# A change to a kernel

A Trainium2 kernel in raw Bass. Each change is traced through the code before it is run; then its result is given, and at the end why.

## The inputs

From the reference program:

~~~python
kernel_name = 'mk_seq_postln_d1_jaxref_r8_b17c87'
_drawn_inputs = setup_inputs
def setup_inputs(seed: int=0):
    np.random.seed(seed)
    _w = jnp.asarray
    def _L0_attn_setup():
        import jax, jax.numpy as jnp
        import numpy as np
        B, N, D = (8, 128, 512)
        H = 8
        HEAD_DIM = D // H
        E = HEAD_DIM // H
        key = jax.random.key(seed)
        ks = jax.random.split(key, 7)
        s = 0.02
        return {'x': jax.random.normal(ks[0], (B, N, D), dtype=jnp.float32), 'Wqk_w': jax.random.normal(ks[1], (2 * HEAD_DIM, D), dtype=jnp.float32) * s, 'Wqk_b': jnp.zeros((2 * HEAD_DIM,), dtype=jnp.float32), 'Wv_w': jax.random.normal(ks[2], (HEAD_DIM, D), dtype=jnp.float32) * s, 'Wv_b': jnp.zeros((HEAD_DIM,), dtype=jnp.float32), 'Wo_w': jax.random.normal(ks[3], (D, HEAD_DIM), dtype=jnp.float32) * s, 'Wo_b': jnp.zeros((D,), dtype=jnp.float32)}
    _L0_attn_in = _L0_attn_setup()
    def _L0_ffn_setup():
        import jax, jax.numpy as jnp
        import numpy as np
        H = 512
        I = 1792
        G = 128
        def dequant(q, s, g=G):
            O, In = q.shape
            return (q.reshape(O, In // g, g).astype(s.dtype) * s[:, :, None]).reshape(O, In)
        key = jax.random.key(seed)
        ks = jax.random.split(key, 7)
        x = jax.random.normal(ks[0], (2, 256, H), dtype=jnp.float32)
        def mk_qlinear(kq, ksc, out_d, in_d):
            q = jax.random.randint(kq, (out_d, in_d), -8, 8, dtype=jnp.int32)
            s = jax.random.uniform(ksc, (out_d, in_d // G), dtype=jnp.float32, minval=0.005, maxval=0.02)
            return (q, s)
        gate_q, gate_s = mk_qlinear(ks[1], ks[2], I, H)
        up_q, up_s = mk_qlinear(ks[3], ks[4], I, H)
        down_q, down_s = mk_qlinear(ks[5], ks[6], H, I)
        return {'x': x, 'gate_q': gate_q, 'gate_s': gate_s, 'up_q': up_q, 'up_s': up_s, 'down_q': down_q, 'down_s': down_s}
    _L0_ffn_in = _L0_ffn_setup()
    _d = {'L0_attn_x': _L0_attn_in['x'], 'L0_attn_Wqk_w': _L0_attn_in['Wqk_w'], 'L0_attn_Wqk_b': _L0_attn_in['Wqk_b'], 'L0_attn_Wv_w': _L0_attn_in['Wv_w'], 'L0_attn_Wv_b': _L0_attn_in['Wv_b'], 'L0_attn_Wo_w': _L0_attn_in['Wo_w'], 'L0_attn_Wo_b': _L0_attn_in['Wo_b'], 'L0_ffn_gate_q': _L0_ffn_in['gate_q'], 'L0_ffn_gate_s': _L0_ffn_in['gate_s'], 'L0_ffn_up_q': _L0_ffn_in['up_q'], 'L0_ffn_up_s': _L0_ffn_in['up_s'], 'L0_ffn_down_q': _L0_ffn_in['down_q'], 'L0_ffn_down_s': _L0_ffn_in['down_s']}
    _x0 = _d['L0_attn_x']
    _d['L0_attn_x'] = jax.random.normal(jax.random.fold_in(jax.random.key(seed), 1), (2, 1024, 512), dtype=_x0.dtype)
    del _x0
    return _d
def setup_inputs(seed=0):
    import zlib
    import numpy as np
    out = dict(_drawn_inputs(seed))
    spreads = {'L0_attn_Wqk_b': (0.0, 0.8), 'L0_attn_Wv_b': (0.0, 0.8), 'L0_attn_Wo_b': (0.0, 0.1)}
    factors = {'L0_attn_Wqk_w': 8.0, 'L0_attn_Wv_w': 8.0, 'L0_attn_Wo_w': 8.0}
    for name, (base, spread) in spreads.items():
        noise = np.random.default_rng([zlib.crc32(name.encode()), seed]).standard_normal(out[name].shape)
        drawn = base * np.exp(spread * noise) if base else spread * noise
        out[name] = jnp.asarray(drawn.astype(out[name].dtype))
    for name, factor in factors.items():
        out[name] = (out[name] * factor).astype(out[name].dtype)
    return out
~~~

## The kernel

This version passes the check below. Parts that the changes do not touch are left out, as marked.

~~~python
from contextlib import ExitStack
import numpy as np
import concourse.bass as bass
from concourse import mybir
ALU = mybir.AluOpType
ACT = mybir.ActivationFunctionType
F32 = mybir.dt.float32
F16 = mybir.dt.float16
BF16 = mybir.dt.bfloat16
I32 = mybir.dt.int32
AX = mybir.AxisListType
P = 128
B, N, D = 2, 1024, 512
T = B * N
H, E = 8, 8
HD = H * E
I = 1792
C = D // P
G = I // P
TB = 512
NB = T // TB
BT = TB // P
KT = N // P
SLOTS = 12
KR = SLOTS * E
MROW = 9 * E
VC = 32
HG = 4
NG = H // HG
STEPS = NG * KT
ALL = NB * STEPS
FG = HG * BT * 2
FIRST = NB * NG * FG
AHEAD = FG + 14
TILES = NB * G
LAG = 6
NM = LAG + 2
EPS = 1e-5
MINUS_ONES = float(np.array([0xBF80BF80], np.uint32).view(np.float32)[0])
def build(nc, x, xT, wqkT, bqk, wvT, bv, woT, gq, gs, uq, us, dq, ds, out):
    ctx = ExitStack()
    with ctx:
        def sb(name, shape, dt):
            return ctx.enter_context(nc.sbuf_tensor(name, shape, dt))
        def sem(name):
            return ctx.enter_context(nc.semaphore(name))
        stack = [sb(f"stack{b}", [P, 2, H * N], BF16) for b in range(B)]
        ks = [stack[b][0:KR, 0, :].rearrange("p (h n) -> p h n", h=H) for b in range(B)]
        qs = [stack[b][0:KR, 1, :].rearrange("p (k h n) -> p k h n", k=N // TB, h=H) for b in range(B)]
        wd = stack[0][:, 0, 0:G * D].bitcast(F16).rearrange("p (g n) -> p g n", g=G)
        yacc = stack[0][:, 1, :].bitcast(F32).rearrange("p (b c n) -> p b c n", b=2, c=C)
        mparts = stack[1][:, 0, 0:2 * NM * TB].bitcast(F16).rearrange("p (s k n) -> p s k n", s=2, k=NM)
        arena = sb("arena", [P, NB, C * TB], F32)
        xt = [arena[:, k, :].rearrange("p (c n) -> p c n", c=C) for k in range(2)]
        vst = [arena[:, 2 + b, :].rearrange("p (k h v) -> p k h v", k=KT, h=H) for b in range(B)]
        x1t = [arena[:, k, :].bitcast(F16).rearrange("p (s c n) -> p s c n", s=2, c=C) for k in range(NB)]
# ... lines 57 to 77 left out
        us_s = sb("us_s", [P, G, C], F32)
        ds_s = sb("ds_s", [P, C, G], F32)
        ident = sb("ident", [P, P], F32)
        mhalf = sb("mhalf", [P, BT], F32)
        warm = sb("warm", [P, 1], F32)
        avt = sb("avt", [P, 2, TB], F32)
        att = sb("att", [P, BT, KR], F32)
        attT = sb("attT", [KR, TB], F32)
        rec = sb("rec", [P, BT, HG], F32)
        mxh = sb("mxh", [P, 2, HG * BT, 2], F32)
        mx = sb("mx", [P, 2, HG * BT], F32)
        mres = sb("mres", [HG * BT, 2, P], F32)
        mp = sb("mp", [HG * BT, 2, 3, P], BF16)
        st = sb("st", [P, BT, 6], F32)
        mv = sb("mv", [P, BT, 2], F32)
        veps = sb("veps", [P, BT], F32)
        rstd = sb("rstd", [P, BT], F32)
        ps = ctx.enter_context(nc.psum_tensor("ps", [P, 8, TB], F32))
        bank = [ps[:, k, :] for k in range(8)]
        AVB, GUB = 6, 4
        RING, TAIL_RING = (4, 5, 7), (0, 1, 2)
        s_xt = [[sem(f"xt_loaded{k}_{c}") for c in range(C)] for k in range(2)]
        s_wqk = sem("qk_weights_loaded")
        s_bqk = sem("qk_bias_loaded")
        s_wv = sem("v_weights_loaded")
        s_wo = sem("out_weights_loaded")
        s_x = [sem(f"x_loaded{b}") for b in range(B)]
        s_gu = sem("gate_up_loaded")
        s_sc = sem("ffn_scales_loaded")
        s_dq = sem("down_q_loaded")
        s_id = sem("identity_ready")
        s_fill = sem("stack_rows_filled")
        s_zero = sem("v_zeroed")
        s_const = sem("constants_set")
        s_proj = sem("projection_full")
        s_projr = sem("projection_read")
        s_vt = sem("v_transposed")
        s_vc = sem("v_placed")
        s_split = sem("qk_residual_ready")
        s_parts = sem("qk_parts_ready")
        s_stk = [sem(f"k_and_q_block0_stacked{b}") for b in range(B)]
# ... lines 119 to 150 left out
        s_tf = sem("results_turned")
        s_tr = sem("results_added")
        s_res = sem("result_ready")
        s_out = sem("output_stored")
        block = ctx.enter_context(nc.Block())
        def ring_at(n):
            first = [("first", AHEAD + 4 * n + j, 0) for j in range(4) if AHEAD + 4 * n + j < FIRST]
            other = []
            f, r = divmod(n + 3, KT)
            if r == 0 and f < NB * NG:
                other.append(("M", f, 0))
            f, r = divmod(n - 9, KT)
            if r == 0 and 0 <= f:
                other.append(("avT", f, 0))
            u, r = divmod(n - STEPS, STEPS)
            if 0 <= u < NB - 1:
                if r == 2:
                    other.append(("attT", u, 0))
                if r in WO_AT:
                    other.append(("wo", u, WO_AT.index(r)))
                if r in X1T_AT:
                    other.append(("x1T", u, X1T_AT.index(r)))
            return first[0:2] + other + first[2:4]
        WO_AT, X1T_AT = (4, 6, 7, 8), (12, 13, 14, 15)
        before = [("first", n, 0) for n in range(AHEAD)]
        before.insert(FG + 5, ("M", 0, 0))
        tail = [("avT", NB * NG - 1, 0), ("attT", NB - 1, 0)] + [("wo", NB - 1, k) for k in range(BT)] \
            + [None, None, None] + [("x1T", NB - 1, c) for c in range(C)]
        def tail_at(t, half):
            i = 2 * t + half
            return [tail[i]] if i < len(tail) and tail[i] else []
        ring_order = before + [use for n in range(ALL) for use in ring_at(n)]
        BEFORE_TAIL = len(ring_order)
        ring_order = ring_order + [use for use in tail if use]
        ring_index = {use: i for i, use in enumerate(ring_order)}
        def ring_bank(*use):
            i = ring_index[use]
            return bank[RING[i % 3] if i < BEFORE_TAIL else TAIL_RING[i % 3]]
        def ring_count(*use):
            return ring_index[use] + 1
        def reader(use):
            return "act" if use[0] in ("attT", "x1T") else "dve"
        read_counts = []
        for i, use in enumerate(ring_order):
            read_counts.append(1 + sum(reader(other) == reader(use) for other in ring_order[:i]))
        def wait_read(engine, *use):
            engine.wait_ge(s_rr[reader(use)], read_counts[ring_index[use]])
        def wait_ring_read(engine, end):
            for name in ("dve", "act"):
                engine.wait_ge(s_rr[name], sum(reader(use) == name for use in ring_order[:end]))
        def k_slot(engine, b, i, j, done):
            r = (3 * i + j) * E
            engine.dma_start(ks[b][r:r + E, :, :], part[j][HD:2 * HD, :]).then_inc(done, 16)
        def q_slot(engine, b, i, j, block, done):
            r = (3 * i + j) * E
            engine.dma_start(qs[b][r:r + E, block, :, :], part[i][0:HD, block * TB:(block + 1) * TB])\
                  .then_inc(done, 16)
        def down_reader(t, c):
            return "act" if c == 3 or (c == 2 and t % 2) else "dve"
        downs = [(t, c) for t in range(TILES) for c in range(C)]
        down_counts, counted = {}, {"dve": 0, "act": 0, "pool": 0}
        for t, c in downs:
            counted[down_reader(t, c)] += 1
            down_counts[t, c] = counted[down_reader(t, c)]
            if down_reader(t, c) == "act" and t % G:
                counted["pool"] += 1
                down_counts[t, c, "pool"] = counted["pool"]
        def wait_down_read(engine, t, c):
            engine.wait_ge(s_dr[down_reader(t, c)], down_counts[t, c])
        def wait_down_added(engine, t, c):
            if (t, c, "pool") in down_counts:
                engine.wait_ge(s_ya, down_counts[t, c, "pool"])
            else:
                wait_down_read(engine, t, c)
        def turn_at(t):
            blk, i = divmod(t, G)
            return (blk - 1, i - LAG) if 1 <= blk < NB and LAG <= i < LAG + BT else None
        @block.sync
        def _(sp):
            def load_xt(b):
                for k in range(2):
                    if b == 0 and k == 0:
                        sp.dma_start(wqk_s[:], wqkT).then_inc(s_wqk, 16)
                    for c in range(C):
                        q0 = (2 * b + k) * TB
                        sp.dma_start(xt[k][:, c, :], xT[c, :, q0:q0 + TB]).then_inc(s_xt[k][c], 16)
                    if b == 0 and k == 0:
                        sp.dma_start(bqk_s[:], bqk).then_inc(s_bqk, 16)
            load_xt(0)
# ... lines 240 to 256 left out
            def max_rows(f):
                u, g = divmod(f, NG)
                sp.wait_ge(s_mrow, f + 1)
                sp.wait_ge(s_rf, ring_count("first", (f + 1) * FG - 1, 0))
                b, k = divmod(u, N // TB)
                for i in range(3):
                    dst = qs[b][MROW + i:MROW + i + 1, k, g * HG:(g + 1) * HG, :]
                    sp.dma_start(dst, mp[:, f % 2, i, :]).then_inc(s_mld[g], 16)
# ... lines 265 to 278 left out
            for blk in range(NB - 1):
                sp.wait_ge(s_res, BT * (blk + 1))
                sp.dma_start(out[blk * BT:(blk + 1) * BT].rearrange("t p n -> p t n"),
                             x1[:, blk * BT:(blk + 1) * BT, :]).then_inc(s_out, 16)
            for t in range(T // P - BT, T // P):
                sp.wait_ge(s_res, t + 1)
                sp.dma_start(out[t], x1[:, t, :]).then_inc(s_out, 16)
            sp.wait_ge(s_out, 16 * (NB - 1 + BT))
        @block.gpsimd
        def _(pool):
# ... lines 289 to 293 left out
            def fill(b):
                for k, value in enumerate((MINUS_ONES, 0.0)):
                    if 2 * b + k:
                        pool.wait_ge(s_fill, 2 * b + k)
                    nc.gpsimd.memset(stack[b][64:96, k, :].bitcast(F32), value).then_inc(s_fill, 1)
            fill(0)
            def inverse(n, tiles=slice(0, BT)):
                pool.wait_ge(s_st, n + 1)
                nc.gpsimd.tensor_scalar(veps[:, tiles], mv[:, tiles, 1], EPS, None, ALU.add).then_inc(s_ve, 1)
                pool.wait_ge(s_ve, n + 1)
                nc.gpsimd.tensor_tensor(rstd[:, tiles], veps[:, tiles], mhalf[:, tiles], ALU.pow).then_inc(s_rstd, 1)
# ... lines 305 to 332 left out
            for i in range(3):
                for j in range(3):
                    q_slot(pool, 1, i, j, 1, s_stq[1])
            def x1_low(u, c):
                pool.wait_ge(s_hi, u * C + c + 1)
                wait_read(pool, "x1T", u, c)
                nc.gpsimd.tensor_tensor(x1t[u][:, 1, c, :], x32[:, c, :], x1t[u][:, 0, c, :], ALU.subtract)\
                  .then_inc(s_lo, 1)
            for u in range(NB - 1):
                inverse(u)
                for c in range(C):
                    x1_low(u, c)
                if u == 0:
                    pool.wait_ge(s_scf, 2 * ALL // B)
# ... lines 347 to 349 left out
            def inner_low(t):
                pool.wait_ge(s_mh, t + 1)
                if t:
                    pool.wait_ge(s_ml, t)
                if t >= NM:
                    pool.wait_ge(s_df, C * (t - NM + 1))
                nc.gpsimd.tensor_tensor(mparts[:, 1, t % NM, :], sg[t % 2], mparts[:, 0, t % NM, :],
                                        ALU.subtract).then_inc(s_ml, 1)
            def sums(t):
                for acc, half, summed, done in ((ag, bg, s_gsum, 3), (au, bu, s_usum, 4)):
                    pool.wait_ge(s_gud, 4 * t + done)
                    nc.gpsimd.tensor_tensor(acc[t % 2], acc[t % 2], half[t % 2], ALU.add).then_inc(summed, 1)
            def add_down(t):
                for c in range(C):
                    if (t, c, "pool") in down_counts:
                        wait_down_read(pool, t, c)
                        wait_down_added(pool, t - 1, c)
                        y = yacc[:, (t // G) % 2, c, :]
                        nc.gpsimd.tensor_tensor(y, yscaled[:, down_counts[t, c, "pool"] % 2, :], y, ALU.add)\
                            .then_inc(s_ya, 1)
            for t in range(TILES + LAG + 1):
                blk, i = divmod(t, G)
                if t == 3:
                    inverse(NB - 1)
                if t > LAG:
                    add_down(t - LAG - 1)
                if 1 <= t <= TILES:
                    inner_low(t - 1)
                if t < TILES:
                    sums(t)
                for half in range(2):
                    for use in tail_at(t, half):
                        if use[0] == "x1T":
                            x1_low(*use[1:])
                if 1 <= blk < NB and i == G - 1:
                    inverse(NB + blk - 1)
            for k in range(BT):
                inverse(2 * NB - 1 + k, slice(k, k + 1))
        @block.scalar
        def _(act):
            def project(b):
                for k in range(2):
                    act.wait_ge(s_proj, 3 * b + k + 1)
                    if b and k == 0:
                        act.wait_ge(s_parts, 6)
                    nc.scalar.activation(qkf[:, k * TB:(k + 1) * TB], bank[k], ACT.Identity, bias=bqk_s[:])\
                      .then_inc(s_projr, 1)
                act.wait_ge(s_proj, 3 * b + 3)
                if b:
                    act.wait_ge(s_vt, b)
                else:
                    act.wait_ge(s_wv, 32)
                nc.scalar.activation(vtmp, bank[2], ACT.Identity, bias=bv_s[:]).then_inc(s_projr, 1)
            def exps(n):
                for pair in range(2):
                    pi = 2 * n + pair
                    act.wait_ge(s_scf, pi + 1)
                    if n >= 2:
                        act.wait_ge(s_av, n - 1)
                    nc.scalar.activation(pbuf[:, pi % 4, :].rearrange("p (a n) -> p a n", a=2),
                                         ps[:, 2 * (pi % 2):2 * (pi % 2) + 2, :], ACT.Exp).then_inc(s_exp, 1)
            def av_out(f):
                act.wait_ge(s_av, (f + 1) * KT)
                if f >= 2:
                    act.wait_ge(s_rf, ring_count("avT", f - 2, 0))
                nc.scalar.activation(avt[:, f % 2, :], bank[AVB], ACT.Copy).then_inc(s_ave, 1)
            def x1_high(u, c):
                act.wait_ge(s_rf, ring_count("x1T", u, c))
                if u == 2:
                    act.wait_ge(s_av, 2 * STEPS)
                nc.scalar.activation(x1t[u][:, 0, c, :], ring_bank("x1T", u, c), ACT.Copy).then_inc(s_hi, 1)
                if u:
                    act.wait_ge(s_lo, C * (u - 1) + c + 1)
                nc.scalar.activation(x32[:, c, :], ring_bank("x1T", u, c), ACT.Copy).then_inc(s_rr["act"], 1)
            def att_out(u):
                act.wait_ge(s_rf, ring_count("attT", u, 0))
                nc.scalar.activation(attT[:], ring_bank("attT", u, 0)[0:KR, :], ACT.Copy).then_inc(s_rr["act"], 1)
            def ring_use(kind, u, k):
                if kind == "x1T":
                    x1_high(u, k)
                if kind == "attT":
                    att_out(u)
            act.wait_ge(s_const, 1)
# ... lines 433 to 436 left out
            for n in range(ALL):
                exps(n)
                if n and n % KT == 0:
                    av_out(n // KT - 1)
                for use in ring_at(n):
                    ring_use(*use)
            av_out(NB * NG - 1)
            def silu(t):
                act.wait_ge(s_gsum, t + 1)
                if t >= 2:
                    act.wait_ge(s_ml, t - 1)
                nc.scalar.activation(sg[t % 2], ag[t % 2], ACT.Silu).then_inc(s_silu, 1)
            def inner_high(t):
                act.wait_ge(s_mul, t + 1)
                if t >= NM:
                    act.wait_ge(s_df, C * (t - NM + 1))
                nc.scalar.activation(mparts[:, 0, t % NM, :], sg[t % 2], ACT.Copy).then_inc(s_mh, 1)
            def down_out(t):
                blk, i = divmod(t, G)
                for c in range(C):
                    if down_reader(t, c) != "act":
                        continue
                    act.wait_ge(s_df, C * t + c + 1)
                    if i == 0:
                        dst = yacc[:, blk % 2, c, :]
                        if blk >= 2:
                            act.wait_ge(s_tf, BT * (blk - 1))
                    else:
                        n = down_counts[t, c, "pool"]
                        dst = yscaled[:, n % 2, :]
                        if n > 2:
                            act.wait_ge(s_ya, n - 2)
                    nc.scalar.activation(dst, bank[c], ACT.Copy, scale=ds_s[:, c, i:i + 1]).then_inc(s_dr["act"], 1)
            act.wait_ge(s_sc, 48)
            act.wait_ge(s_av, ALL)
            def scale_group(t, c):
                i = t % G
                for n, (dst, scl) in enumerate((((ag, bg)[c // 2], gs_s), ((au, bu)[c // 2], us_s))):
                    act.wait_ge(s_guf, 8 * t + 2 * c + n + 1)
                    if t >= 2:
                        act.wait_ge(((s_silu, s_mul), (s_gsum, s_usum))[c // 2][n], t - 1)
                    nc.scalar.activation(dst[t % 2], bank[GUB + n], ACT.Copy, scale=scl[:, i, c:c + 1])\
                      .then_inc(s_a0, 1)
            for t in range(TILES + LAG):
                if t < TILES:
                    scale_group(t, 0)
                for use in tail_at(t, 0):
                    ring_use(*use)
                if 1 <= t <= TILES:
                    silu(t - 1)
                if t < TILES:
                    scale_group(t, 2)
                if 1 <= t <= TILES:
                    inner_high(t - 1)
                for use in tail_at(t, 1):
                    ring_use(*use)
                if t >= LAG:
                    down_out(t - LAG)
        @block.tensor
        def _(pe):
            def projections(b):
                def qk(k, c):
                    pe.wait_ge(s_xt[k][c], 16 * (b + 1))
                    if b and c == 0:
                        pe.wait_ge(s_projr, 3 * b)
                    mm = nc.tensor.matmul(bank[k], wqk_s[:, c, :], xt[k][:, c, :], start=(c == 0), stop=(c == C - 1))
                    if c == C - 1:
                        mm.then_inc(s_proj, 1)
                def v(c):
                    for k in range(2):
                        mm = nc.tensor.matmul(bank[2][k * HD:(k + 1) * HD, :], wv_s[:, c, :], xt[k][:, c, :],
                                              start=(c == 0), stop=(c == C - 1))
                    if c == C - 1:
                        mm.then_inc(s_proj, 1)
                def vt():
                    pe.wait_ge(s_projr, 3 * (b + 1))
                    if b:
                        pe.wait_ge(s_vc, 2 * b)
                    else:
                        pe.wait_ge(s_id, 2)
                    for t in range(BT):
                        mm = nc.tensor.transpose(bank[3][:, t * P:(t + 1) * P], vtmp[:, t * P:(t + 1) * P], ident[:])
                    mm.then_inc(s_vt, 1)
                return [(qk, k, c) for k in range(2) for c in range(C)] + [(v, c) for c in range(C)] + [(vt,)]
            def first_pass(n):
                u, r = divmod(n, H * BT * 2)
                h, r = divmod(r, BT * 2)
                qt, half = divmod(r, 2)
                b, k = divmod(u, N // TB)
                if n == 0:
                    pe.wait_ge(s_stk[0], 16 * 12)
                    pe.wait_ge(s_stp, 16 * 6)
                elif n % (4 * FG) == 0:
                    pe.wait_ge(s_stk[b], 16 * 18)
                elif n % (2 * FG) == 0:
                    pe.wait_ge(s_stq[b], 16 * 9)
                nc.tensor.matmul(ring_bank("first", n, 0), qs[b][:, k, h, qt * P:(qt + 1) * P],
                                 ks[b][:, h, half * TB:(half + 1) * TB], start=True, stop=True).then_inc(s_rf, 1)
            def ring_use(kind, u, k):
                if ring_index[kind, u, k] >= 3:
                    wait_read(pe, *ring_order[ring_index[kind, u, k] - 3])
                if (kind, u, k) == tail[0]:
                    pe.wait_ge(s_exp, 2 * ALL)
                dst = ring_bank(kind, u, k)
                if kind == "first":
                    first_pass(u)
                    return
                if kind == "M":
                    pe.wait_ge(s_mxc, u + 1)
                    mm = nc.tensor.transpose(dst[0:HG * BT, 0:P], mx[:, u % 2, :], ident[:])
                elif kind == "avT":
                    pe.wait_ge(s_ave, u + 1)
                    for t in range(BT):
                        mm = nc.tensor.transpose(dst[:, t * P:(t + 1) * P], avt[:, u % 2, t * P:(t + 1) * P], ident[:])
                elif kind == "attT":
                    wait_read(pe, "avT", NG * u + 1, 0)
                    for t in range(BT):
                        mm = nc.tensor.transpose(dst[0:KR, t * P:(t + 1) * P], att[:, t, :], ident[:])
                elif kind == "wo":
                    if k == 0:
                        pe.wait_ge(s_wo, 16)
                        wait_read(pe, "attT", u, 0)
                    mm = nc.tensor.matmul(dst, attT[:, k * P:(k + 1) * P], wo_s[:], start=True, stop=True)
                else:
                    pe.wait_ge(s_x1, u + 1)
                    for t in range(BT):
                        mm = nc.tensor.transpose(dst[:, t * P:(t + 1) * P], x1[:, u * BT + t, k * P:(k + 1) * P],
                                                 ident[:])
                mm.then_inc(s_rf, 1)
            def scores(n, pair):
# ... lines 567 to 569 left out
                pi = 2 * n + pair
                if kt == 0 and pair == 0:
                    pe.wait_ge(s_mld[g], 16 * 3 * (u + 1))
                if pi >= 2:
# ... lines 574 to 576 left out
                for j in range(2):
                    h = g * HG + 2 * pair + j
                    mm = nc.tensor.matmul(bank[2 * (pi % 2) + j], ks[b][:, h, kt * P:(kt + 1) * P],
                                          qs[b][:, k, h, :], start=True, stop=True)
                mm.then_inc(s_scf, 1)
            def av(n):
# ... lines 583 to 586 left out
                if n == 0:
                    pe.wait_ge(s_vc, 2 * B)
                if kt == 0 and n:
                    pe.wait_ge(s_ave, n // KT)
                for j in range(HG):
                    mm = nc.tensor.matmul(bank[AVB][j * VC:(j + 1) * VC, :], vst[b][:, kt, g * HG + j, :],
                                          pbuf[:, (2 * n + j // 2) % 4, (j % 2) * TB:(j % 2 + 1) * TB],
                                          start=(kt == 0), stop=(kt == KT - 1))
                mm.then_inc(s_av, 1)
            def piece(p):
                p[0](*p[1:])
# ... lines 598 to 603 left out
            for n, use in enumerate(before):
                ring_use(*use)
                if n >= 8 and n % 2 and later:
                    piece(later.pop(0))
            for n in range(ALL):
                uses = ring_at(n)
                late = 2 if len(uses) >= 4 else 0
                scores(n, 0)
                for use in uses[0:1]:
                    ring_use(*use)
                scores(n, 1)
                for use in uses[1:len(uses) - late]:
                    ring_use(*use)
                if n:
                    av(n - 1)
                for use in uses[max(1, len(uses) - late):]:
                    ring_use(*use)
            av(ALL - 1)
            def down(t, c):
                i = t % G
                if c == 0:
                    pe.wait_ge(s_ml, t + 1)
                if t == 0 and c == 0:
                    pe.wait_ge(s_dq, 32)
                    wait_ring_read(pe, len(ring_order))
                if t:
                    wait_down_read(pe, t - 1, c)
                turns = sum(turn_at(k) is not None for k in range(t + LAG))
                if c == 0 and turns:
                    pe.wait_ge(s_tr, turns)
                for a in range(2):
                    mm = nc.tensor.matmul(bank[c], wd[:, i, c * P:(c + 1) * P], mparts[:, a, t % NM, :],
                                          start=(a == 0), stop=(a == 1))
                mm.then_inc(s_df, 1)
            def turn(blk, k, dst):
                for c in range(C):
                    wait_down_added(pe, blk * G + G - 1, c)
                    mm = nc.tensor.transpose(dst[:, c * P:(c + 1) * P], yacc[:, blk % 2, c, k * P:(k + 1) * P], ident[:])
                mm.then_inc(s_tf, 1)
            pe.wait_ge(s_gu, 16 * 2 * C)
            wait_ring_read(pe, BEFORE_TAIL)
            for t in range(TILES + LAG):
                blk, i = divmod(t, G)
                if t < TILES and i == 0:
                    pe.wait_ge(s_hi, C * (blk + 1))
                    pe.wait_ge(s_lo, C * (blk + 1))
                for j in range(8):
                    if t < TILES:
                        c, n = divmod(j, 2)
                        w = (wg, wu)[n]
                        if j >= 4 or t:
                            pe.wait_ge((s_a0, s_gud)[c % 2], 4 * t + 2 * (c // 2) + n - 1)
                        elif j == AVB - GUB:
                            pe.wait_ge(s_ave, NB * NG)
                        for a in range(2):
                            mm = nc.tensor.matmul(bank[GUB + j % 4], w[:, c, i * P:(i + 1) * P], x1t[blk][:, a, c, :],
                                                  start=(a == 0), stop=(a == 1))
                        mm.then_inc(s_guf, 1)
                        if j in (2, 6):
                            for use in tail_at(t, j // 4):
                                ring_use(*use)
                    if t >= LAG and j in (3, 7):
                        down(t - LAG, j // 2 - 1)
                        down(t - LAG, j // 2)
                if turn_at(t):
                    wait_down_read(pe, t - LAG, 0)
                    turn(*turn_at(t), bank[0])
            for k in range(BT):
                wait_down_read(pe, TILES - 1, k)
                turn(NB - 1, k, bank[k])
        @block.vector
        def _(dve):
            nc.vector.memset(mhalf[:], -0.5).then_inc(s_const, 1)
            nc.vector.memset(att[:], 0.0).then_inc(s_zero, 1)
            nc.vector.memset(arena[:, 2:4, :], 0.0).then_inc(s_zero, 1)
            dve.wait_ge(s_zero, 2)
            nc.vector.memset(att[:, :, HD:HD + 1], 1.0)
            for b in range(B):
                nc.vector.memset(vst[b][:, :, :, E:E + 1], float(HD) ** 0.5)
            def split(k):
                cols = slice(k * TB, (k + 1) * TB)
                dve.wait_ge(s_projr, k + 1)
                nc.vector.tensor_copy(part[0][:, cols], qkf[:, cols]).then_inc(s_parts, 1)
                dve.wait_ge(s_parts, 3 * k + 1)
                nc.vector.tensor_tensor(res1[:, cols], qkf[:, cols], part[0][:, cols], ALU.subtract)\
                  .then_inc(s_split, 1)
                dve.wait_ge(s_split, k + 1)
                nc.vector.tensor_copy(part[1][:, cols], res1[:, cols]).then_inc(s_parts, 1)
                dve.wait_ge(s_parts, 3 * k + 2)
                nc.vector.tensor_tensor(part[2][:, cols], res1[:, cols], part[1][:, cols], ALU.subtract)\
                  .then_inc(s_parts, 1)
            def place_v(b):
                dve.wait_ge(s_vt, b + 1)
                for k in range(2):
                    src = bank[3].rearrange("p (t k h e) -> p t k h e", t=BT, k=2, h=H)[:, :, k, :, :]
                    nc.vector.tensor_copy(vst[b][:, k * BT:(k + 1) * BT, :, 0:E], src).then_inc(s_vc, 1)
            def reduce(n):
                f, r = divmod(n, HG * BT * 2)
                qh, half = divmod(r, 2)
                dve.wait_ge(s_rf, ring_count("first", n, 0))
                nc.vector.tensor_reduce(mxh[:, f % 2, qh, half:half + 1], ring_bank("first", n, 0), AX.X, ALU.max)\
                  .then_inc(s_rr["dve"], 1)
            def combine(f):
                wait_read(dve, "first", (f + 1) * FG - 1, 0)
                if f >= 2:
                    dve.wait_ge(s_rf, ring_count("M", f - 2, 0))
                nc.vector.tensor_tensor(mx[:, f % 2, :], mxh[:, f % 2, :, 0], mxh[:, f % 2, :, 1], ALU.max)\
                  .then_inc(s_mxc, 1)
# ... lines 712 to 726 left out
            def normalise(f):
                dve.wait_ge(s_rf, ring_count("avT", f, 0))
                g = f % NG
                src = ring_bank("avT", f, 0).rearrange("p (t h v) -> p t h v", t=BT, h=HG)
                nc.vector.reciprocal(rec[:], src[:, :, :, E]).then_inc(s_rec, 1)
                dve.wait_ge(s_rec, f + 1)
                dst = att[:, :, g * HG * E:(g + 1) * HG * E].rearrange("p t (h e) -> p t h e", h=HG)
                nc.vector.tensor_tensor(dst, src[:, :, :, 0:E], rec[:].unsqueeze(3).to_broadcast([P, BT, HG, E]),
                                        ALU.mult).then_inc(s_rr["dve"], 1)
            def add_attention(u, t):
                dve.wait_ge(s_rf, ring_count("wo", u, t))
                if t == 0:
                    dve.wait_ge(s_x[u * TB // N], 16)
                x1_t = x1[:, u * BT + t, :]
                nc.vector.tensor_tensor(x1_t, ring_bank("wo", u, t), x1_t, ALU.add).then_inc(s_rr["dve"], 1)
                wait_read(dve, "wo", u, t)
                nc.vector.bn_stats(st[:, t, :], x1_t).then_inc(s_bn, 1)
            def mean_variance(n):
                dve.wait_ge(s_bn, BT * (n + 1))
                for t in range(BT):
                    op = nc.vector.bn_aggr(mv[:, t, :], st[:, t, :])
                op.then_inc(s_st, 1)
            def apply(n, done, tiles=range(BT)):
                blk = n % NB
                dve.wait_ge(s_rstd, n + 1)
                for t in tiles:
                    x1_t = x1[:, blk * BT + t, :]
                    op = nc.vector.tensor_scalar(x1_t, x1_t, mv[:, t, 0:1], rstd[:, t:t + 1], ALU.subtract, ALU.mult)
                    if done is s_res:
                        op.then_inc(s_res, 1)
                if done is not s_res and t == BT - 1:
                    op.then_inc(done, 1)
            split(0)
            split(1)
            place_v(0)
            def ring_use(kind, u, k):
                if kind == "first":
                    reduce(u)
                    if (u + 1) % FG == 0:
                        combine(u // FG)
                elif kind == "M":
                    split_max(u)
                elif kind == "avT":
                    normalise(u)
                elif kind == "wo":
                    add_attention(u, k)
            for n, use in enumerate(before):
                ring_use(*use)
                if n == AHEAD - 2:
                    place_v(1)
            for n in range(ALL):
                for use in ring_at(n):
                    ring_use(*use)
                if n > STEPS and n % STEPS == 8:
                    mean_variance(n // STEPS - 1)
                if n > STEPS and n % STEPS in (10, 11):
                    half = n % STEPS - 10
                    apply(n // STEPS - 1, s_x1, range(2 * half, 2 * half + 2))
            def product(t):
                dve.wait_ge(s_silu, t + 1)
                dve.wait_ge(s_usum, t + 1)
                nc.vector.tensor_tensor(sg[t % 2], sg[t % 2], au[t % 2], ALU.mult).then_inc(s_mul, 1)
            def down_out(t, c):
                if down_reader(t, c) != "dve":
                    return
                blk, i = divmod(t, G)
                dve.wait_ge(s_df, C * t + c + 1)
                y, scl = yacc[:, blk % 2, c, :], ds_s[:, c, i:i + 1]
                if t == 0:
                    dve.wait_ge(s_sc, 48)
                if i == 0:
                    if blk >= 2:
                        dve.wait_ge(s_tf, BT * (blk - 1))
                    op = nc.vector.tensor_scalar(y, bank[c], scl, None, ALU.mult)
                else:
                    wait_down_added(dve, t - 1, c)
                    op = nc.vector.scalar_tensor_tensor(out=y, in0=bank[c], scalar=scl, in1=y, op0=ALU.mult, op1=ALU.add)
                op.then_inc(s_dr["dve"], 1)
            def add_result(blk, k, src):
                n = BT * blk + k
                dve.wait_ge(s_tf, n + 1)
                nc.vector.tensor_tensor(x1[:, n, :], src, x1[:, n, :], ALU.add).then_inc(s_tr, 1)
                dve.wait_ge(s_tr, n + 1)
                nc.vector.bn_stats(st[:, k, :], x1[:, n, :]).then_inc(s_bn, 1)
            for t in range(TILES + LAG):
                blk, i = divmod(t, G)
                if t and turn_at(t - 1):
                    add_result(*turn_at(t - 1), bank[0])
                for c in (1, 3):
                    for n, (acc, scl) in enumerate((((ag, bg)[c // 2], gs_s), ((au, bu)[c // 2], us_s))):
                        if t < TILES:
                            dve.wait_ge(s_guf, 8 * t + 2 * c + n + 1)
                            dve.wait_ge(s_a0, 4 * t + c + n)
                            nc.vector.scalar_tensor_tensor(out=acc[t % 2], in0=bank[GUB + 2 + n],
                                                           scalar=scl[:, i, c:c + 1], in1=acc[t % 2],
                                                           op0=ALU.mult, op1=ALU.add).then_inc(s_gud, 1)
                    for use in tail_at(t, c // 2):
                        ring_use(*use)
                    if t >= LAG:
                        down_out(t - LAG, c - 1)
                        down_out(t - LAG, c)
                    if c == 1 and 1 <= t <= TILES:
                        product(t - 1)
                if t == 2:
                    mean_variance(NB - 1)
                if t == 3:
                    apply(NB - 1, s_x1)
                if 1 <= blk < NB and i == LAG + BT:
                    mean_variance(NB + blk - 1)
                if blk >= 2 and i < BT:
                    apply(NB + blk - 2, s_res, [i])
            for k in range(BT):
                add_result(NB - 1, k, bank[k])
                dve.wait_ge(s_bn, BT * (2 * NB - 1) + k + 1)
                nc.vector.bn_aggr(mv[:, k, :], st[:, k, :]).then_inc(s_st, 1)
            for k in range(BT):
                x1_t = x1[:, (NB - 1) * BT + k, :]
                dve.wait_ge(s_rstd, 2 * NB + k)
                nc.vector.tensor_scalar(x1_t, x1_t, mv[:, k, 0:1], rstd[:, k:k + 1], ALU.subtract, ALU.mult)\
                  .then_inc(s_res, 1)
def kernel(L0_attn_x, L0_attn_Wqk_w, L0_attn_Wqk_b, L0_attn_Wv_w, L0_attn_Wv_b, L0_attn_Wo_w, L0_attn_Wo_b,
           L0_ffn_gate_q, L0_ffn_gate_s, L0_ffn_up_q, L0_ffn_up_s, L0_ffn_down_q, L0_ffn_down_s):
    import concourse.bacc as bacc
    from concourse.bass_utils import run_bass_kernel_spmd
    x = np.asarray(L0_attn_x).reshape(T, D)
    wqk, bqk = np.asarray(L0_attn_Wqk_w), np.asarray(L0_attn_Wqk_b)
    wqk = wqk.reshape(H, E, 2, D).transpose(2, 1, 0, 3).reshape(2 * HD, D)
    bqk = bqk.reshape(H, E, 2).transpose(2, 1, 0).reshape(2 * HD, 1)
    bv = np.asarray(L0_attn_Wv_b)
    wo = np.zeros((KR, D), np.float32)
    wo[0:HD] = np.asarray(L0_attn_Wo_w).T
# ... lines 858 to 875 left out
    args = [nc.dram_tensor(name, a.shape, mybir.dt.from_np(a.dtype), kind="ExternalInput").ap()
            for name, a in arrays.items()]
    out = nc.dram_tensor("out", (T // P, P, D), F32, kind="ExternalOutput").ap()
    build(nc, *args, out)
    r = run_bass_kernel_spmd(nc, [arrays], core_ids=[0])
    return r.results[0]["out"].reshape(B, N, D)
~~~

## The check

Each version is built for the chip and then run in the instruction-level simulator with its race detector on. The run must end, and the outputs must be finite and agree with the reference within bounds. A version can fail by a data race, a semaphore race, a deadlock, NaN or inf, wrong values, a read of memory that it has not written, or a refusal by the build. The simulator fills memory that was never written with NaN and refuses most reads of bytes that still belong to an earlier tile.

## Change 1, to the kernel above

~~~diff
--- before.py
+++ after.py
@@ -33,7 +33,7 @@
 FIRST = NB * NG * FG
 AHEAD = FG + 14
 TILES = NB * G
-LAG = 6
+LAG = 3
 NM = LAG + 2
 EPS = 1e-5
 MINUS_ONES = float(np.array([0xBF80BF80], np.uint32).view(np.float32)[0])
@@ -95,7 +95,7 @@
         ps = ctx.enter_context(nc.psum_tensor("ps", [P, 8, TB], F32))
         bank = [ps[:, k, :] for k in range(8)]
         AVB, GUB = 6, 4
-        RING, TAIL_RING = (4, 5, 7), (0, 1, 2)
+        RING = (4, 5, 7)
         s_xt = [[sem(f"xt_loaded{k}_{c}") for c in range(C)] for k in range(2)]
         s_wqk = sem("qk_weights_loaded")
         s_bqk = sem("qk_bias_loaded")
@@ -175,17 +175,16 @@
         before = [("first", n, 0) for n in range(AHEAD)]
         before.insert(FG + 5, ("M", 0, 0))
         tail = [("avT", NB * NG - 1, 0), ("attT", NB - 1, 0)] + [("wo", NB - 1, k) for k in range(BT)] \
-            + [None, None, None] + [("x1T", NB - 1, c) for c in range(C)]
-        def tail_at(t, half):
-            i = 2 * t + half
-            return [tail[i]] if i < len(tail) and tail[i] else []
+            + [None, None] + [("x1T", NB - 1, c) for c in range(C)]
+        def tail_at(t):
+            return [tail[t]] if 0 <= t < len(tail) and tail[t] else []
         ring_order = before + [use for n in range(ALL) for use in ring_at(n)]
         BEFORE_TAIL = len(ring_order)
         ring_order = ring_order + [use for use in tail if use]
         ring_index = {use: i for i, use in enumerate(ring_order)}
         def ring_bank(*use):
             i = ring_index[use]
-            return bank[RING[i % 3] if i < BEFORE_TAIL else TAIL_RING[i % 3]]
+            return bank[RING[i % 3] if i < BEFORE_TAIL else 0]
         def ring_count(*use):
             return ring_index[use] + 1
         def reader(use):
@@ -206,7 +205,7 @@
             engine.dma_start(qs[b][r:r + E, block, :, :], part[i][0:HD, block * TB:(block + 1) * TB])\
                   .then_inc(done, 16)
         def down_reader(t, c):
-            return "act" if c == 3 or (c == 2 and t % 2) else "dve"
+            return "act" if c == 3 else "dve"
         downs = [(t, c) for t in range(TILES) for c in range(C)]
         down_counts, counted = {}, {"dve": 0, "act": 0, "pool": 0}
         for t, c in downs:
@@ -369,7 +368,7 @@
                             .then_inc(s_ya, 1)
             for t in range(TILES + LAG + 1):
                 blk, i = divmod(t, G)
-                if t == 3:
+                if t == 7:
                     inverse(NB - 1)
                 if t > LAG:
                     add_down(t - LAG - 1)
@@ -377,10 +376,9 @@
                     inner_low(t - 1)
                 if t < TILES:
                     sums(t)
-                for half in range(2):
-                    for use in tail_at(t, half):
-                        if use[0] == "x1T":
-                            x1_low(*use[1:])
+                for use in tail_at(t - 1):
+                    if use[0] == "x1T":
+                        x1_low(*use[1:])
                 if 1 <= blk < NB and i == G - 1:
                     inverse(NB + blk - 1)
             for k in range(BT):
@@ -480,7 +478,7 @@
             for t in range(TILES + LAG):
                 if t < TILES:
                     scale_group(t, 0)
-                for use in tail_at(t, 0):
+                for use in tail_at(t - 1):
                     ring_use(*use)
                 if 1 <= t <= TILES:
                     silu(t - 1)
@@ -488,8 +486,6 @@
                     scale_group(t, 2)
                 if 1 <= t <= TILES:
                     inner_high(t - 1)
-                for use in tail_at(t, 1):
-                    ring_use(*use)
                 if t >= LAG:
                     down_out(t - LAG)
         @block.tensor
@@ -534,7 +530,7 @@
                                  ks[b][:, h, half * TB:(half + 1) * TB], start=True, stop=True).then_inc(s_rf, 1)
             def ring_use(kind, u, k):
                 if ring_index[kind, u, k] >= 3:
-                    wait_read(pe, *ring_order[ring_index[kind, u, k] - 3])
+                    wait_read(pe, *ring_order[ring_index[kind, u, k] - (3 if ring_index[kind, u, k] < BEFORE_TAIL else 1)])
                 if (kind, u, k) == tail[0]:
                     pe.wait_ge(s_exp, 2 * ALL)
                 dst = ring_bank(kind, u, k)
@@ -625,12 +621,14 @@
                     pe.wait_ge(s_ml, t + 1)
                 if t == 0 and c == 0:
                     pe.wait_ge(s_dq, 32)
-                    wait_ring_read(pe, len(ring_order))
                 if t:
                     wait_down_read(pe, t - 1, c)
-                turns = sum(turn_at(k) is not None for k in range(t + LAG))
-                if c == 0 and turns:
-                    pe.wait_ge(s_tr, turns)
+                if c == 0:
+                    for use in tail_at(t + LAG - 1):
+                        wait_read(pe, *use)
+                    if turn_at(t + LAG - 1):
+                        blk, k = turn_at(t + LAG - 1)
+                        pe.wait_ge(s_tr, BT * blk + k + 1)
                 for a in range(2):
                     mm = nc.tensor.matmul(bank[c], wd[:, i, c * P:(c + 1) * P], mparts[:, a, t % NM, :],
                                           start=(a == 0), stop=(a == 1))
@@ -659,14 +657,14 @@
                             mm = nc.tensor.matmul(bank[GUB + j % 4], w[:, c, i * P:(i + 1) * P], x1t[blk][:, a, c, :],
                                                   start=(a == 0), stop=(a == 1))
                         mm.then_inc(s_guf, 1)
-                        if j in (2, 6):
-                            for use in tail_at(t, j // 4):
-                                ring_use(*use)
                     if t >= LAG and j in (3, 7):
                         down(t - LAG, j // 2 - 1)
                         down(t - LAG, j // 2)
+                if t >= LAG and (tail_at(t) or turn_at(t)):
+                    wait_down_read(pe, t - LAG, 0)
+                for use in tail_at(t):
+                    ring_use(*use)
                 if turn_at(t):
-                    wait_down_read(pe, t - LAG, 0)
                     turn(*turn_at(t), bank[0])
             for k in range(BT):
                 wait_down_read(pe, TILES - 1, k)
@@ -810,6 +808,8 @@
                 nc.vector.bn_stats(st[:, k, :], x1[:, n, :]).then_inc(s_bn, 1)
             for t in range(TILES + LAG):
                 blk, i = divmod(t, G)
+                for use in tail_at(t - 1):
+                    ring_use(*use)
                 if t and turn_at(t - 1):
                     add_result(*turn_at(t - 1), bank[0])
                 for c in (1, 3):
@@ -820,16 +820,14 @@
                             nc.vector.scalar_tensor_tensor(out=acc[t % 2], in0=bank[GUB + 2 + n],
                                                            scalar=scl[:, i, c:c + 1], in1=acc[t % 2],
                                                            op0=ALU.mult, op1=ALU.add).then_inc(s_gud, 1)
-                    for use in tail_at(t, c // 2):
-                        ring_use(*use)
                     if t >= LAG:
                         down_out(t - LAG, c - 1)
                         down_out(t - LAG, c)
-                    if c == 1 and 1 <= t <= TILES:
+                    if c == (3 if t == TILES else 1) and 1 <= t <= TILES:
                         product(t - 1)
-                if t == 2:
+                if t == 6:
                     mean_variance(NB - 1)
-                if t == 3:
+                if t == 7:
                     apply(NB - 1, s_x1)
                 if 1 <= blk < NB and i == LAG + BT:
                     mean_variance(NB + blk - 1)
~~~

### Trace

1. The diff, in order.
   - `LAG` goes 6 to 3, so `NM` goes 8 to 5. This touches `mparts`, `turn_at` and every `range(TILES + LAG)`.
   - `TAIL_RING` is removed. All tail uses go to `bank[0]`.
   - `tail_at(t)` gives one use per trip, with two `None` entries instead of three.
   - `down_reader`: only c == 3 goes to the Scalar engine; c == 2 is always Vector.
   - Pool: `inverse(NB - 1)` moves to t == 7, and `x1_low` follows `tail_at(t - 1)`.
   - Scalar: the second tail loop is removed, and the first uses `tail_at(t - 1)`.
   - Tensor: the ring wait is one use back in the tail; `wait_ring_read(pe, len(ring_order))` is removed; `down` waits for the previous trip's use or turn; tail uses run at the end of the trip after `wait_down_read`.
   - Vector: tail uses run at the start of the trip; `product` is placed later at t == TILES; `mean_variance(NB - 1)` moves to 6 and `apply(NB - 1, s_x1)` to 7.

2. Numbers: T = 2048, NB = 4, G = 14, TILES = 56, BT = 4, C = 4, T // P = 16. `tail` holds avT (0), attT (1), wo 0..3 (2..5), None (6, 7), x1T 0..3 (8..11).

3. Is `bank[0]` free at the first tail use? On Tensor at the end of t = 0, `pe.wait_ge(s_exp, 2 * ALL)` covers the last Exp reads of banks 0 to 3. The chain wait, index minus 1, covers the last body ring use. For later tail uses the chain waits for the use before, which now shares the bank. The removed whole-ring wait had also covered banks 1 and 2 as tail banks; no tail use writes them now, and their scores are covered by `s_exp`. This closes.

4. Does the tail deadlock? attT at the end of t = 1 waits for the Vector read of avT, issued at Vector's start of t = 1, which needs only Tensor's end of t = 0. wo 0 at the end of t = 2 waits for Scalar's `att_out` in trip 2, after `scale_group(2, 0)`, which needs j = 0, 1 of trip 2, already issued. wo 1 at the end of t = 3 waits for `wait_down_read(0, 0)`, which Vector performs in trip 3 once `down(0, 0)` is done. `down(0, 0)` waits for `tail_at(2)`, wo 0, read at Vector's start of trip 3. No cycle.

5. Is block 3's normalisation ready for x1T? wo 3 is written at the end of t = 5 and added at Vector's start of t = 6, and `mean_variance(3)` follows at the end of t = 6. Pool's `inverse(3)` starts its t = 7, and Vector's `apply(3, s_x1)` ends t = 7. Tensor's x1T 0 at the end of t = 8 waits `s_x1` >= 4. x1T 3 is written at t = 11 and split at t = 12; the blk 3 reads start at t = 42 behind `s_hi` and `s_lo` of 16. Closed.

6. `bank[0]` between down, tail and turn: at trip 8, `down(5, 0)` precedes x1T 0, and `wait_down_read(pe, 5, 0)` separates them. At trip 9, `down(6, 0)` waits for `tail_at(8)`, the Scalar read of x1T 0. For turns, `turn_at(17)` is (0, 0); `down(15, 0)` in trip 18 evaluates `turn_at(17)` and waits `s_tr` >= 1, raised at Vector's start of trip 18. The last mid-run turn is t = 48, and trip 49 waits `s_tr` >= 12. Closed.

7. `mparts` with five slots: `inner_high(5)` reuses slot 0 and waits `s_df` >= 4, which is `down(0, *)` complete. It runs in Scalar trip 6, while `down(0)` is in Tensor trip 3. At the end, `inner_low(55)` runs in Pool trip 56 and `down(55)` in Tensor trip 58. No cycle.

8. Readers: the pool counts now come only from c == 3 with t % 14 != 0, one per tile. `yscaled` slot n % 2 is reused behind `s_ya` >= n - 2. `add_down(55)` falls in Pool trip 59, and its range ends at 59 inclusive. At t = 56 `product(55)` comes after `down_out(53, 3)`, which depends on `down(53)` and not on tile 55. Closed.

9. Statistics and normalisation of results with LAG = 3. Block 0 is turned at t = 17..20 and added at 18..21, `mean_variance(4)` is at i == 7 (t = 21), `inverse(4)` at t = 27, and `apply(4, s_res, [i])` at t = 28..31. Block 1: turned 31..34, added 32..35, statistics 35, inverse 41, applied 42..45. Block 2: turned 45..48, added 46..49, statistics 49, inverse 55, applied at blk == 4, which is t = 56..59.

10. Does the Vector loop reach t = 59? It is `for t in range(TILES + LAG)`, now range(59), so the last trip is t = 58. The line `if blk >= 2 and i < BT: apply(NB + blk - 2, s_res, [i])` therefore runs for i = 0, 1, 2 with blk == 4 and never for i = 3. With the old LAG = 6 the range ended at 61, which included 59. Tile x1[:, 11] is never normalised, and one `s_res` increment is gone.

11. Is that increment made up elsewhere? The closing Vector loops give `add_result`, then four `tensor_scalar` on tiles 12..15, each `.then_inc(s_res, 1)`. No other printed line raises `s_res`; `apply` with `s_x1` does not. The total is 4 + 4 + 3 + 4 = 15.

12. The consumer: sync waits `s_res` >= 4, 8 and 12 for the three block stores, then `sp.wait_ge(s_res, t + 1)` for t = 12..15, so 13, 14, 15, 16. The value 12 is reached only when tile 12 is finished, and the store of block 2 then sends tile 11 unnormalised. Values 13, 14 and 15 pass one tile late. The wait for 16 can never be met. `s_out` then also stays short of its final count.

13. Could another failure come first? All `s_res` increments come from Vector in queue order, and the late waits only make stores safer for tiles 12..14. Tile 11's last writer is `add_result` at t = 49, ahead of the later Vector operations. Pool's final `inverse(7 + k)` waits `s_st` >= 8 + k, reached through seven `mean_variance` plus the closing `bn_aggr`, so it needs no missing event. The wrong tile would show only if the run ended.

14. Weighing: the tail rearrangement holds under its waits; the shortened Vector loop does not. The missing trip 59 leaves `s_res` at 15 against a wait for 16, on every schedule. The wrong values in tile 11 rank second, since the outputs are compared only after a run that ends. The forecast is a hang on the sync queue's last output wait.

Verdict before the run: it deadlocks (chance of passing: 2 in 100).

### Result

The version deadlocked.

~~~text
DeadlockException: Deadlock detected!
simulate(): machine quiescent with 5 timeline(s) still parked — deadlock:
  Core 0: SP is stuck at I-163 (DMACopy, kernel.py:284): result_ready (Sem167) is 15 and must be >= 16. Everything found on this core that adds to it has run; DVE I-8618 (TensorScalarPtr, kernel.py:843) is the last in program order.
  Core 0: PE is stuck at I-8627 (EventSemaphore, just after kernel.py:639): barrier_Pool_Activation_PE_DVE_SP_release (Sem97) is 0 and must be >= 1. PL I-8634 (EventSemaphore) would add 4, but comes 1 instruction after I-8633, where PL is stuck.
  Core 0: ACT is stuck at I-8625 (EventSemaphore, just after kernel.py:467): barrier_Pool_Activation_PE_DVE_SP_release (Sem97) is 0 and must be >= 1. PL I-8634 (EventSemaphore) would add 4, but comes 1 instruction after I-8633, where PL is stuck.
  Core 0: PL is stuck at I-8633 (EventSemaphore, just after kernel.py:303): barrier_Pool_Activation_PE_DVE_SP_gather (Sem96) is 3 and must be >= 4. SP I-8630 (Drain, just after kernel.py:284) would add 1, but comes 2 instructions after I-163, where SP is stuck.
  Core 0: DVE is stuck at I-8629 (EventSemaphore, just after kernel.py:843): barrier_Pool_Activation_PE_DVE_SP_release (Sem97) is 0 and must be >= 1. PL I-8634 (EventSemaphore) would add 4, but comes 1 instruction after I-8633, where PL is stuck.
~~~

## Trying a fix

Steps 10 to 12 already found it: SP's I-163 holds at `result_ready` 15 against 16 because tile 11's `apply` belongs to the absent trip 59. A repair must supply that call after trip 58, ahead of the last block's `add_result` calls, which lead to `mv` and `rstd` being overwritten.

~~~diff
--- before.py
+++ after.py
@@ -834,4 +834,6 @@
                 if blk >= 2 and i < BT:
                     apply(NB + blk - 2, s_res, [i])
+            for i in range(LAG, BT):
+                apply(2 * NB - 2, s_res, [i])
             for k in range(BT):
                 add_result(NB - 1, k, bank[k])
~~~

With `LAG` 3 the added loop runs once: `apply(6, s_res, [3])` normalises tile 11 and makes the total 16, in tile order. Its wait, `s_rstd` >= 7, needs only `inverse(6)` from Pool trip 55, and `inverse(7)` follows later Vector work. The hang came at the final store, so earlier waits were met. The remaining risk is wrong values that the hang hid, perhaps through left-out aliases of `x32` or `yscaled`; that weighs little. Chance of passing: 90 in 100.

The patched version passed the check.

The run confirms the cure: with the added call after trip 58 the kernel ends and its outputs agree with the reference (the patched version was not run on a chip). The patch keeps every line of change 1 and gives up no part of it. Any smaller `LAG` shifts more calls into the added loop, since its range runs from `LAG` to `BT`, though no other value was run. The try's "must supply that call after trip 58" is too strict: Pool's `inverse(6)` is in trip 55, so trip 58 could also have held the call, behind tile 10's (not run).

## Why change 1 failed

A wait above the sum of all increments in the program never passes; the rule rests on the code's arithmetic and the message. Before the change the same Vector lines were safe because `LAG` = 6 ran the loop to t = 61, past t = 59, the trip of tile 11's `apply`.

A chip would hang as well: the Trainium skill's page on debugging hangs lists unsatisfiable semaphore waits as a cause (not run).

The trace in hindsight. The forecast before the first run was right, and steps 10 to 12 decided it. Step 8 has one slip: "`down_out(53, 3)`, which depends on `down(53)`". On Vector that call returns at once, since `down_reader(53, 3)` is "act"; the call that waits there is `down_out(53, 2)`. Its conclusion on order still holds. The unnormalised tile 11, ranked second, is absent from the patched version, whose added call covers it. The passing run also supports steps 3 to 7 for this checker, as it keeps the tail on `bank[0]` and five `mparts` slots. The total of 15 in step 11 took it that the left-out lines raise no `s_res`; the message bears that out.

To carry over. When a constant that sets a pipeline's lag also sets a loop's length, recompute the last trip of every piece of deferred work in that loop, and total its semaphore increments against the largest wait.
